# Softmax-scan copies moved from the vector engine to the scalar engine, and the vector engine's per-group schedule re-interleaved

A Trainium2 kernel in raw Bass, reviewed for correctness before it was run.

## The reference

~~~python
import numpy as np
import jax
import jax.numpy as jnp
def _softmax(x, axis=-1):
    return jax.nn.softmax(x, axis=axis)
def _gelu(x):
    return jax.nn.gelu(x, approximate=True)
def _silu(x):
    return jax.nn.silu(x)
def _sigmoid(x):
    return jax.nn.sigmoid(x)
def _layernorm(x, axis=-1, eps=1e-05):
    m = jnp.mean(x, axis=axis, keepdims=True)
    v = jnp.var(x, axis=axis, keepdims=True)
    return (x - m) / jnp.sqrt(v + eps)
def _scatter_add(tgt, idx, src, axis=0):
    return tgt.at[idx].add(src)
def _segment_sum(src, seg, n):
    return jax.ops.segment_sum(src, seg, n)
kernel_name = 'mk_gnn_resnorm_d2_gnn_r8_e5390e'
def setup_inputs(seed: int=0):
    np.random.seed(seed)
    _w = jnp.asarray
    def _rec_inputs():
        import jax
        import jax.numpy as jnp
        _gk = jax.random.key(seed)
        x = -0.000202 + 1 * jax.random.normal(jax.random.fold_in(_gk, 1), (6250, 128), jnp.float32)
        _s = jax.random.randint(jax.random.fold_in(_gk, 2), (100000,), 0, 6250, jnp.int32)
        _d = jax.random.randint(jax.random.fold_in(_gk, 3), (100000,), 0, 6250, jnp.int32)
        _loop = jnp.arange(6250, dtype=jnp.int32)
        src = jnp.concatenate([_s, _d, _loop])
        dst = jnp.concatenate([_d, _s, _loop])
        _o = jnp.argsort(dst, stable=True)
        src = src[_o]
        dst = dst[_o]
        edge_weight = jax.random.uniform(jax.random.fold_in(_gk, 13), (206250,), jnp.float32, 0.0, 1)
        return (x, src, dst, edge_weight)
    x, src, dst, edge_weight = _rec_inputs()
    def _L0_gnn_setup():
        import jax, jax.numpy as jnp
        import numpy as np
        N_NODES = 6250
        N_EDGES = 200000
        IN_CH = 128
        HEAD = 8
        OUT_CH = 16
        LEAKY_ALPHA = 0.3
        key = jax.random.key(seed)
        k1, k2, k3, k4, k5, k6 = jax.random.split(key, 6)
        x = jax.random.normal(k1, (N_NODES, IN_CH), dtype=jnp.float32)
        w1 = jax.random.normal(k2, (IN_CH, HEAD * OUT_CH), dtype=jnp.float32) * (1.0 / np.sqrt(IN_CH))
        w2 = jax.random.normal(k3, (IN_CH, HEAD * OUT_CH), dtype=jnp.float32) * (1.0 / np.sqrt(IN_CH))
        a = jax.random.normal(k4, (1, HEAD * OUT_CH), dtype=jnp.float32) * 0.1
        src = jax.random.randint(k5, (N_EDGES,), 0, N_NODES, dtype=jnp.int32)
        tgt = jax.random.randint(k6, (N_EDGES,), 0, N_NODES, dtype=jnp.int32)
        return {'x': x, 'w1': w1, 'w2': w2, 'a': a, 'src': src, 'tgt': tgt}
    _L0_gnn_all = _L0_gnn_setup()
    _L0_gnn_in = {k: v for k, v in _L0_gnn_all.items() if k in ('w1', 'w2', 'a')}
    del _L0_gnn_all
    def _L1_gnn_setup():
        import jax, jax.numpy as jnp
        import numpy as np
        N_NODES = 1250
        N_EDGES = 80000
        FEAT_DIM = 128
        AGG_STRENGTH = 0.3
        EPS = 1e-08
        key = jax.random.key(seed)
        k1, k2, k3, k4 = jax.random.split(key, 4)
        features = jax.random.normal(k1, (N_NODES, FEAT_DIM), dtype=jnp.float32)
        edge_weights = jax.random.uniform(k2, (N_EDGES,), dtype=jnp.float32)
        src = jax.random.randint(k3, (N_EDGES,), 0, N_NODES, dtype=jnp.int32)
        tgt = jax.random.randint(k4, (N_EDGES,), 0, N_NODES, dtype=jnp.int32)
        edges = jnp.stack([src, tgt], axis=1)
        return {'features': features, 'edge_weights': edge_weights, 'edges': edges}
    _L1_gnn_all = _L1_gnn_setup()
    _L1_gnn_in = {k: v for k, v in _L1_gnn_all.items() if k in ()}
    del _L1_gnn_all
    return {'x': x, 'src': src, 'dst': dst, 'edge_weight': edge_weight, 'L0_gnn_w1': _L0_gnn_in['w1'], 'L0_gnn_w2': _L0_gnn_in['w2'], 'L0_gnn_a': _L0_gnn_in['a']}
def reference(x, src, dst, edge_weight, L0_gnn_w1, L0_gnn_w2, L0_gnn_a):
    import jax
    import jax.numpy as jnp
    def _L0_gnn_ref(x, w1, w2, a, src, tgt):
        import jax, jax.numpy as jnp
        import numpy as np
        N_NODES = 6250
        N_EDGES = 200000
        IN_CH = 128
        HEAD = 8
        OUT_CH = 16
        LEAKY_ALPHA = 0.3
        hi = x[src] @ w1
        hj = x[tgt] @ w2
        e = jax.nn.leaky_relu(hi + hj, negative_slope=LEAKY_ALPHA)
        e = e * a
        logits = e.reshape(-1, HEAD, OUT_CH).sum(axis=-1)
        seg_max = jax.ops.segment_max(logits, tgt, num_segments=N_NODES)
        seg_max = jnp.where(jnp.isfinite(seg_max), seg_max, 0.0)
        exp = jnp.exp(logits - seg_max[tgt])
        seg_sum = jax.ops.segment_sum(exp, tgt, num_segments=N_NODES)
        attn = exp / seg_sum[tgt]
        msg = hi.reshape(-1, HEAD, OUT_CH) * attn[:, :, None]
        out = jax.ops.segment_sum(msg, tgt, num_segments=N_NODES)
        return out.reshape(N_NODES, HEAD * OUT_CH)
    def _L1_gnn_ref(features, edge_weights, edges):
        import jax, jax.numpy as jnp
        import numpy as np
        N_NODES = 1250
        N_EDGES = 80000
        FEAT_DIM = 128
        AGG_STRENGTH = 0.3
        EPS = 1e-08
        n_nodes = features.shape[0]
        src = edges[:, 0]
        tgt = edges[:, 1]
        msgs = features[src] * edge_weights[:, None]
        enhanced = jax.ops.segment_sum(msgs, tgt, num_segments=n_nodes)
        counts = jax.ops.segment_sum(edge_weights, tgt, num_segments=n_nodes)
        counts = jnp.maximum(counts, EPS)
        enhanced = enhanced / counts[:, None]
        mask = (counts > EPS).astype(features.dtype)[:, None]
        a = AGG_STRENGTH
        return features * (1.0 - a * mask) + enhanced * (a * mask)
    edge_index_t = jnp.stack([src, dst], axis=1)
    x = _layernorm(x + _L0_gnn_ref(x, L0_gnn_w1, L0_gnn_w2, L0_gnn_a, src, dst), axis=-1)
    x = _layernorm(x + _L1_gnn_ref(x, edge_weight, edge_index_t), axis=-1)
    return x
_drawn_inputs = setup_inputs
def setup_inputs(seed=0):
    import zlib
    import numpy as np
    out = dict(_drawn_inputs(seed))
    spreads = {}
    factors = {}
    for name, (base, spread) in spreads.items():
        noise = np.random.default_rng([zlib.crc32(name.encode()), seed]).standard_normal(out[name].shape)
        drawn = base * np.exp(spread * noise) if base else spread * noise
        out[name] = jnp.asarray(drawn.astype(out[name].dtype))
    for name, factor in factors.items():
        out[name] = (out[name] * factor).astype(out[name].dtype)
    return out
~~~

## The kernel before

This version passed the check below.

Parts that the change does not touch are left out, as marked.

~~~python
import concourse.bass as bass
from concourse import mybir
from contextlib import ExitStack
def graph_kernel(nc, x, src, dst, edge_weight, w1, w2, a, out):
    fp32, bf16, i32, i16 = mybir.dt.float32, mybir.dt.bfloat16, mybir.dt.int32, mybir.dt.int16
    ALU, ACT, AX = mybir.AluOpType, mybir.ActivationFunctionType, mybir.AxisListType
    ds = bass.ds
    P = 128
    N, C = x.shape
    E = src.shape[0]
    HEADS, CH = 8, 16
    SLOPE, MIX = 0.3, 0.3
    EPS_COUNT, EPS_NORM = 1e-8, 1e-5
    ET, NT = -(-E // P), -(-N // P)
    K = 16
    NG = -(-(ET + NT - 1) // K)
    NS = NG * K
    SM = NS // P
    NA = NT + 1
    B, J = 4, K // 4
    RING = 4
    QW = NS // 4
    FULL_E, TAIL_E = E // P, E % P
    FULL_N, TAIL_N = N // P, N % P
    WX = C + HEADS
    W1 = C + 1
    SLOTS = K + 1
    BIG = 1e30
    NO_NODE = 1000000
    CT = 7
    CHUNKS = NT // CT
    ACT_TILES = 4
    XB = 4
    BLOCKS = -(-NT // XB)
    assert NS % P == 0 and NT % CT == 0 and K * HEADS == P and TAIL_E and TAIL_N
    assert NG % RING == 0 and BLOCKS * XB <= RING * K
    def dram(name, shape, dt):
        return nc.dram_tensor(name, shape, dt, kind="Internal").ap()
# ... lines 39 to 45 left out
    with ctx:
        def sb(name, shape, dt=fp32):
            return ctx.enter_context(nc.sbuf_tensor(name, shape, dt))
        def ps(name, shape=(P, 512), dt=fp32):
            return ctx.enter_context(nc.psum_tensor(name, list(shape), dt))
        def sem(name):
            return ctx.enter_context(nc.semaphore(name))
        def sems(names):
            return [sem(n) for n in names.split()]
        neg_iota = sb("neg_iota", [P, P])
# ... lines 56 to 77 left out
        S = sb("S", [P, RING * K, P])
# ... lines 79 to 84 left out
        ST = sb("ST", [P, 2, B * P])
# ... lines 86 to 107 left out
        TR = 8
# ... lines 109 to 117 left out
        psA = ps("psA")
        psB = ps("psB")
        consts, memsets, fills, fills2 = sems("consts memsets fills fills2")
        w_in, x_in, last_in, rows_made = sems("w_in x_in last_in rows_made")
        pre, w_ready = sems("pre w_ready")
        passed_ready, passed_used, tiles_row, col_ps, col_ready = sems(
            "passed_ready passed_used tiles_row col_ps col_ready")
        xT_ps, xT_sb, h_ps = sems("xT_ps xT_sb h_ps")
        h_sb = sems("h_sb0 h_sb1")
        hi_out = sem("hi_out")
        table_in = [sem(f"table_in{m}") for m in range(TR)]
        tab_ready, tab_ps, tab_out, local_out = sems("tab_ready tab_ps tab_out local_out")
        locals_out, prev_in, starts_out, next_in, through_out = sems(
            "locals_out prev_in starts_out next_in through_out")
        starts_made, through_made, node_tiles_ready = sems("starts_made through_made node_tiles_ready")
        idx_ready, neg_ready = sems("idx_ready neg_ready")
        rows_in = [[sem(f"rows_in{p}{j}") for j in range(J)] for p in range(RING)]
        flags_in = [sem("flags_in0"), sem("flags_in1")]
        square_done, S_ready, ST_ps, ST_sb, U_ready, relu_done, reduced, logits_ready = sems(
            "square_done S_ready ST_ps ST_sb U_ready relu_done reduced logits_ready")
        logitsT, scan1, scan2, rows_ps, rows_sb, scan_up, updown_sb, updown_ps, scan3, scan4, maxT = sems(
            "logitsT scan1 scan2 rows_ps rows_sb scan_up updown_sb updown_ps scan3 scan4 maxT")
        shift1, shift2, below_ready, weights_ready, rescale_ps, rescale_log, rescale_sb, rescaled = sems(
            "shift1 shift2 below_ready weights_ready rescale_ps rescale_log rescale_sb rescaled")
        msg_ready, sums_ps, added = sems("msg_ready sums_ps added")
        idx1_ready, local1_ready, S1_ready, sums1_ps, added1 = sems(
            "idx1_ready local1_ready S1_ready sums1_ps added1")
        rows1_in = [[sem(f"rows1_in{p}{j}") for j in range(J)] for p in range(RING)]
        fin_merged, fin_v, fin_stats, fin_var, fin_std, fin_rs, fin_act, fin_dve = (
            [sem(f"{n}{rnd}") for rnd in range(2)] for n in
            "fin_merged fin_v fin_stats fin_var fin_std fin_rs fin_act fin_dve".split())
        x1_out, out_done, acc1_zero, acc1_odd_zero = sems("x1_out out_done acc1_zero acc1_odd_zero")
        passed_by = {e: sem(f"passed_by_{e}") for e in ("pe", "pool")}
        block = ctx.enter_context(nc.Block())
        def number(G):
            return G[0] * RING + G[1]
        def half(G):
            return G[0] * (RING // 2) + G[1] // 2
        def lap(G):
            return G[0] + G[1] // RING
        def slot(G):
            return G[1] % RING * K
        def parity(G):
            return G[1] % 2
        def near(G, n):
            return G[0], G[1] + n
        def early(G, n):
            return isinstance(G[0], int) and number(G) < n
        def groups(engine, one):
            for g in range(RING):
                one((0, g))
            with engine.Fori(0, NG // RING - 1) as it:
                base = engine.snap(it + 1)
                for step in range(RING):
                    one((base, step))
        def last_group(n=0):
            return 0, NG - 1 + n
        def block_tiles(m):
            return range(m * XB, min(m * XB + XB, NT))
        def merge(engine, c, width, done):
            at = acc[:, c * CT:(c + 1) * CT, :, 0:width]
            engine.tensor_tensor(at[:, :, 0, :], at[:, :, 0, :], at[:, :, 1, :], ALU.add).then_inc(done, 1)
        @block.sync
        def _(sp):
# ... lines 182 to 227 left out
            def flags(G):
                if not early(G, 2):
                    sp.wait_ge(scan4, number(G) - 1)
                part = starts_flat[ds(number(G) * (K * P), K * P + P)]
                for h in range(HEADS):
                    sp.dma_start(starts[h * K:h * K + K, parity(G), 0:P], part[0:K * P].rearrange("(k e) -> k e", e=P)) \
                        .then_inc(flags_in[parity(G)], 16)
                    sp.dma_start(starts[h * K:h * K + K, parity(G), P:P + 1],
                                 part[P:K * P + P].rearrange("(k e) -> k e", e=P)[:, 0:1]).then_inc(flags_in[parity(G)], 16)
                for d in range(2):
                    sp.dma_start(through[0:1, parity(G), d, :, 1 - d:1 - d + K],
                                 through_flat[d:d + 1, ds(number(G) * K, K)].rearrange("o (b k) -> o b k", b=1)
                                 .to_broadcast([1, HEADS, K])).then_inc(flags_in[parity(G)], 16)
            with nc.allow_non_contiguous_dma(reason="the next tile's first element"):
                groups(sp, flags)
# ... lines 243 to 253 left out
        def _(pool):
# ... lines 255 to 258 left out
            pool.iota(tile_no[:, :], [[1, SM]], base=0, channel_multiplier=SM,
                      allow_small_or_imprecise_dtypes=True).then_inc(consts, 1)
            pool.memset(ones_bf[:, :], 1.0).then_inc(consts, 1)
            pool.memset(ident[:, :], 0.0).then_inc(consts, 1)
            pool.wait_ge(consts, 3)
            pool.affine_select(out=ident[:, :], in_=ident[:, :], compare_op=ALU.not_equal, fill=1.0,
                               base=0, pattern=[[-1, P]], channel_multiplier=1).then_inc(consts, 1)
            pool.iota(iota, [[1, NS]], base=0, channel_multiplier=0,
                      allow_small_or_imprecise_dtypes=True).then_inc(consts, 1)
            pool.iota(step_no[:, :], [[P, SM]], base=0, channel_multiplier=1,
                      allow_small_or_imprecise_dtypes=True).then_inc(consts, 1)
            pool.iota(neg_iota[:, :], [[-1, P]], base=0, channel_multiplier=0,
                      allow_small_or_imprecise_dtypes=True).then_inc(consts, 1)
            pool.memset(acc[:, :, :, :], 0.0).then_inc(fills2, 1)
            pool.wait_ge(rows_made, 16 * 12)
# ... lines 274 to 282 left out
            for rnd, (table, width, arrived, ready, used) in enumerate((
                    (hi_rows, WX, rows_in, idx_ready, sums_ps), (x1_rows, C, rows1_in, idx1_ready, sums1_ps))):
                if rnd == 1:
                    for c in range(CHUNKS):
                        pool.wait_ge(added, NS)
                        merge(pool, c, WX, fin_merged[0])
                    pool.wait_ge(fin_merged[0], CHUNKS)
# ... lines 290 to 306 left out
        def _(pe):
# ... lines 308 to 317 left out
            for m in range(max(BLOCKS, SM)):
# ... lines 319 to 326 left out
                if m < BLOCKS:
                    pe.wait_ge(xT_sb, m + 1)
                    pe.wait_ge(w_ready, 2)
                    for i, t in enumerate(block_tiles(m)):
                        if t >= 2:
                            pe.wait_ge(h_sb[t % 2], 2 * (t // 2))
                        pe.matmul(psP[t % 2][:, 0:2 * WX], ST[:, m % 2, i * P:i * P + P],
                                  w12[:, :, :].rearrange("p a w -> p (a w)"), start=True, stop=True).then_inc(h_ps, 1)
                if m == SM - 1:
                    pe.wait_ge(tiles_row, 4)
# ... lines 337 to 340 left out
            for m in range(SM):
# ... lines 342 to 348 left out
                pe.transpose(bank[:, P:2 * P], local_s[:, m, :], ident[:, :])
                pe.transpose(bank[:, 2 * P:3 * P], tables[:, m % TR, 2, :].bitcast(fp32), ident[:, :]).then_inc(tab_ps, 1)
            def turn_S(G, j):
                b = number(G) * J + j
# ... lines 353 to 358 left out
            tile_of = [0] * K
            def node_tiles(G):
                _, values = nc.values_load_multi_w_load_instructions(
                    node_tile_row[0:1, ds(number(G) * K, K)], [mybir.EngineType.PE], min_val=0, max_val=NA - 1,
                    skip_runtime_bounds_check_because="a step's node tile is at most NT")
                tile_of[:] = values
            def spread(G, j):
# ... lines 366 to 372 left out
                U = psU[j % 2]
# ... lines 374 to 378 left out
                for k in range(B):
                    left, tile = ST[:, j % 2, k * P:k * P + P], ds(tile_of[j * B + k], 1)
                    pe.matmul(U[:, k * P:k * P + P], left, hj[:, tile, 0:C], start=False, stop=True, skip_group_check=True)
                    mm = pe.matmul(linear[:, j * B + k, :], left, hj[:, tile, C:WX], start=False, stop=True,
                                   skip_group_check=True)
                mm.then_inc(U_ready, 1)
            def turn_logits(Q):
                q = number(Q)
                pe.wait_ge(logits_ready, q + 1)
                if not early(Q, 1):
                    pe.wait_ge(scan4, q)
                if not early(Q, 2):
                    pe.wait_ge(below_ready, q - 1)
                    pe.sem_inc(passed_by["pe"], 1)
                pe.transpose(psA[:, 0:P], logits[:, slot(Q) // K, :, :].rearrange("p h k -> p (h k)"), ident[:, :]).then_inc(logitsT, 1)
            def turn_ends(Q):
                q = number(Q)
                pe.wait_ge(scan2, q + 1)
                if not early(Q, 2):
                    pe.wait_ge(rescale_log, q - 1)
                pe.transpose(psB[0:1, 0:P], scan_b[:, P - 1:P], ident[:, :])
                pe.transpose(psB[0:1, P:2 * P], scan_b[:, 0:1], ident[:, :]).then_inc(rows_ps, 1)
            def turn_updown(Q):
                pe.wait_ge(updown_sb, number(Q) * 2 + 2)
                pe.sem_inc(passed_by["pe"], 1)
                pe.transpose(psB[:, 256:257], updown[0:1, 0, :], ident[0:1, 0:1])
                pe.transpose(psB[:, 257:258], updown[0:1, 1, :], ident[0:1, 0:1]).then_inc(updown_ps, 1)
            def turn_max(Q):
                pe.wait_ge(scan4, number(Q) + 1)
                if not early(Q, 1):
                    pe.wait_ge(below_ready, number(Q))
                    pe.sem_inc(passed_by["pe"], 1)
                pe.transpose(psA[:, P:2 * P], scan_b[:, :], ident[:, :]).then_inc(maxT, 1)
            def spread_shift(Q, more):
                if more:
                    pe.wait_ge(rows_sb, number(Q) * 3 + 6)
                    pe.sem_inc(passed_by["pe"], 1)
                pe.wait_ge(shift2, number(Q) + 1)
                pe.matmul(psB[:, 264:264 + HEADS], S[0:1, slot(Q), :], shift[0:1, 1, :], start=True, stop=True) \
                    .then_inc(rescale_ps, 1)
            def sums(Q, j):
                pe.wait_ge(msg_ready, number(Q) * J + (j + 1))
                for i in range(2):
                    n = (number(Q) * J + j) * 2 + i
                    if not (early(Q, 1) and j == 0):
                        pe.wait_ge(added, n * 2 - 2)
                    for e in range(2):
                        k = j * B + i * 2 + e
                        mm = pe.matmul(psP[i][:, e * 256:e * 256 + WX], S[:, slot(Q) + k, :], rows[:, slot(Q) + k, :],
                                       start=True, stop=True)
                    mm.then_inc(sums_ps, 1)
            def weave(G, spreads=True, chain=True, middle=True, summing=True):
                H, Q, O, L = (near(G, n) for n in (1, -1, -2, -3))
                for j in range(J):
                    if spreads:
                        if j == 0:
                            node_tiles(G)
# ... lines 436 to 473 left out
        def _(act):
            for m in range(BLOCKS):
                ts = block_tiles(m)
                act.wait_ge(xT_ps, m + 1)
                if m >= 2:
                    act.wait_ge(h_ps, block_tiles(m - 2)[-1] + 1)
                act.activation(ST[:, m % 2, 0:len(ts) * P], (psA, psB)[m % 2][:, 0:len(ts) * P], ACT.Copy).then_inc(xT_sb, 1)
                for i, t in enumerate(ts):
                    if t % 2 == 0:
                        act.wait_ge(h_ps, t + 1)
                        act.activation(rows[:, m * XB + i, :], psP[0][:, 0:WX], ACT.Copy).then_inc(h_sb[0], 1)
                        act.activation(hj[:, t, :], psP[0][:, WX:2 * WX], ACT.Copy).then_inc(h_sb[0], 1)
            def onehot(G, j):
                g = number(G)
                act.wait_ge(neg_ready, g + 1)
                if not early(G, RING):
                    act.wait_ge(sums_ps, g * (2 * J) + (2 * (j + 1) - 2 * RING * J))
                s0 = slot(G) + j * B
                for k in range(B):
                    op = act.activation(S[:, s0 + k, :], neg_iota[:, :], ACT.Square, scale=-1.0,
                                        bias=neg_local_g[:, parity(G), j * B + k:j * B + k + 1])
                op.then_inc(square_done, 1)
                act.wait_ge(square_done, g * J + (j + 1))
                act.activation(S[:, s0:s0 + B, :], S[:, s0:s0 + B, :], ACT.Relu, scale=-1.0, bias=one_col[:, :]).then_inc(S_ready, 1)
            def copy_ST(G, j):
                b = number(G) * J + j
                act.wait_ge(ST_ps, b + 1)
                if not (early(G, 1) and j < 2):
                    act.wait_ge(U_ready, b - 1)
                act.activation(ST[:, j % 2, :], psT[:, :], ACT.Copy).then_inc(ST_sb, 1)
            def exps(Q):
                q = number(Q)
                act.wait_ge(below_ready, q + 1)
                act.activation(rows[:, slot(Q):slot(Q) + K, C:WX].rearrange("p k h -> p h k"),
                               below[:, :].rearrange("p (h k) -> p h k", k=K), ACT.Exp).then_inc(weights_ready, 1)
            def exp_shift(Q):
                act.wait_ge(rescale_log, number(Q) + 1)
                act.activation(rescale[:, parity(Q), :], rescale[:, parity(Q), :], ACT.Exp).then_inc(rescale_sb, 1)
            def weave(G):
                H, O = near(G, 1), near(G, -2)
                copy_ST(G, 1)
                onehot(H, 0)
                copy_ST(G, 2)
                if not early(G, 2):
                    exps(O)
                onehot(H, 1)
                copy_ST(G, 3)
                onehot(H, 2)
                copy_ST(H, 0)
                if not early(G, 2):
                    exp_shift(O)
                onehot(H, 3)
            act.wait_ge(through_made, 2)
            act.wait_ge(starts_out, 32)
            for j in range(J):
                onehot((0, 0), j)
                if j == 0:
                    copy_ST((0, 0), 0)
            groups(act, weave)
            for n in (-1, 0):
                exps(last_group(n))
                exp_shift(last_group(n))
            for rnd in range(2):
                for c in range(CHUNKS + 1):
                    if c < CHUNKS:
                        act.wait_ge(fin_var[rnd], c + 1)
                        act.activation(rstd[:, c % 2, 0, :], mv[:, c % 2, :, 1], ACT.Sqrt, bias=eps_col[:, :]).then_inc(fin_std[rnd], 1)
                    if c >= 1:
                        act.wait_ge(fin_rs[rnd], c)
                        for i in range(ACT_TILES):
                            xt = x_sb[:, (c - 1) * CT + i, :]
                            act.activation(xt, xt, ACT.Identity, bias=rstd[:, (c - 1) % 2, 2, i:i + 1],
                                           scale=rstd[:, (c - 1) % 2, 1, i:i + 1]).then_inc(fin_act[rnd], 1)
        @block.vector
        def _(dve):
            dve.memset(x_sb[:, FULL_N:NT, :], 0.0).then_inc(fills, 1)
            dve.memset(eps_col[:, :], EPS_NORM).then_inc(fills, 1)
            dve.memset(one_col[:, :], 1.0).then_inc(fills, 1)
            dve.memset(small[:, 3, :], -BIG).then_inc(fills, 1)
            dve.memset(up[:, :, :], -BIG).then_inc(fills, 1)
            dve.memset(first_max[:, :, :], -BIG).then_inc(fills, 1)
            dve.wait_ge(last_in, 32)
            dve.wait_ge(consts, 7)
            dve.tensor_scalar(last_tile[:, :], last_dst[:, :], P.bit_length() - 1, None, ALU.logical_shift_right).then_inc(pre, 1)
            dve.wait_ge(pre, 1)
            dve.tensor_tensor(ends_at[:, :], last_tile[:, :], tile_no[:, :], ALU.add).then_inc(pre, 1)
            dve.wait_ge(pre, 2)
            def compare(c):
# ... lines 562 to 571 left out
            for i in range(2):
                dve.tensor_reduce(w12[:, i, C:WX], weighted[:, i * C:i * C + C].rearrange("p (h c) -> p h c", h=HEADS),
                                  AX.X, ALU.add).then_inc(pre, 1)
            dve.wait_ge(pre, 7)
            for i in range(2):
                dve.tensor_scalar(w12[:, i, C:WX], w12[:, i, C:WX], SLOPE, None, ALU.mult).then_inc(w_ready, 1)
            for m in range(max(BLOCKS, SM)):
                if m + 2 < SM:
# ... lines 580 to 584 left out
                if m < BLOCKS:
                    for i, t in enumerate(block_tiles(m)):
                        if t % 2:
                            dve.wait_ge(h_ps, t + 1)
                            dve.tensor_copy(rows[:, m * XB + i, :], psP[1][:, 0:WX]).then_inc(h_sb[1], 1)
                            dve.tensor_copy(hj[:, t, :], psP[1][:, WX:2 * WX]).then_inc(h_sb[1], 1)
            dve.wait_ge(tiles_row, 4)
            dve.tensor_tensor(node_tile_row[:, 0:NS], iota[0:1, :], edge_tile_row, ALU.subtract).then_inc(pre, 1)
            dve.wait_ge(col_ps, 1)
            dve.tensor_copy(edge_tile_col[:, :], psA[:, 0:SM]).then_inc(col_ready, 1)
            dve.tensor_tensor(first_node[:, :], step_no[:, :], psA[:, 0:SM], ALU.subtract).then_inc(pre, 1)
            dve.memset(node_tile_row[:, NS:NS + K], 0).then_inc(node_tiles_ready, 1)
            dve.wait_ge(pre, 8)
# ... lines 598 to 602 left out
            dve.memset(neg_local[:, NS:NS + K], 0.0).then_inc(fills, 1)
            dve.memset(through[:, :, :, :, :], -BIG).then_inc(fills, 1)
            dve.wait_ge(pre, 10)
            def spread_table(m):
# ... lines 607 to 624 left out
            def next_local(G):
                dve.tensor_copy(neg_local_g[:, parity(G), :], neg_local[:, ds(number(G) * K, K)]).then_inc(neg_ready, 1)
            dve.wait_ge(tab_out, SM)
            dve.wait_ge(local_out, SM)
# ... lines 629 to 634 left out
            dve.wait_ge(pre, 11)
            dve.tensor_scalar(prev_s, prev_s, -BIG, None, ALU.mult).then_inc(starts_made, 1)
            dve.wait_ge(starts_made, 1)
            dve.tensor_reduce(first_node[:, :], prev_s[:, :, 1:P], AX.X, ALU.min).then_inc(pre, 1)
            dve.wait_ge(pre, 12)
            dve.tensor_tensor(small[:, 1, :], first_node[:, :], prev_s[:, :, 0], ALU.add).then_inc(through_made, 1)
            dve.wait_ge(next_in, 16)
            dve.tensor_tensor(small[:, 2, :], first_node[:, :], small[:, 0, :], ALU.add).then_inc(through_made, 1)
            def relu(G, j):
                b = number(G) * J + j
                if not (early(G, 1) and j == 0):
                    dve.wait_ge(reduced, b)
                dve.wait_ge(U_ready, b + 1)
                dve.scalar_tensor_tensor(out=weighted[:, :].rearrange("p (k c) -> p k c", k=B),
                                         in0=psU[j % 2][:, :].rearrange("p (k c) -> p k c", k=B), scalar=0.0,
                                         in1=a_relu[:, :].rearrange("p (o c) -> p o c", o=1).to_broadcast([P, B, C]),
                                         op0=ALU.max, op1=ALU.mult).then_inc(relu_done, 1)
            def reduce(G, j):
                dve.wait_ge(relu_done, number(G) * J + (j + 1))
                dve.tensor_reduce(logits[:, slot(G) // K, :, j * B:j * B + B].rearrange("p h k -> p k h"),
                                  weighted[:, :].rearrange("p (k h c) -> p k h c", k=B, h=HEADS), AX.X, ALU.add) \
                    .then_inc(reduced, 1)
            def add_linear(G):
                dve.wait_ge(reduced, number(G) * J + J)
                at = logits[:, slot(G) // K, :, :].rearrange("p h k -> p (h k)")
                dve.tensor_tensor(at, at, psL[:, 0:P], ALU.add).then_inc(logits_ready, 1)
            def flat(t, back=False):
                t = t.rearrange("o h s -> o (h s)")
                return t[:, ::-1] if back else t
            def scan_tiles(Q):
                q = number(Q)
                dve.wait_ge(flags_in[parity(Q)], (half(Q) + 1) * (16 * (2 * HEADS + 2)))
                dve.wait_ge(logitsT, q + 1)
                dve.tensor_tensor_scan(scan_a[:, :], starts[:, parity(Q), 0:P], psA[:, 0:P], -BIG, ALU.add, ALU.max).then_inc(scan1, 1)
                dve.wait_ge(scan1, q + 1)
                dve.tensor_tensor_scan(scan_b[:, ::-1], starts[:, parity(Q), 1:P + 1][:, ::-1], scan_a[:, ::-1], -BIG,
                                       ALU.add, ALU.max).then_inc(scan2, 1)
            def scan_group(Q):
                q = number(Q)
                dve.wait_ge(rows_ps, q + 1)
                dve.tensor_copy(last_max[:, :, 0:1], up[:, :, K:SLOTS]).then_inc(rows_sb, 1)
                dve.tensor_copy(last_max[:, :, 1:SLOTS], psB[0:1, 0:P].rearrange("o (h k) -> o h k", k=K)).then_inc(rows_sb, 1)
                dve.tensor_copy(first_max[:, :, 0:K], psB[0:1, P:2 * P].rearrange("o (h k) -> o h k", k=K)).then_inc(rows_sb, 1)
                dve.wait_ge(rows_sb, q * 3 + 3)
                dve.tensor_tensor_scan(flat(up[:, :, :]), flat(through[0:1, parity(Q), 0]), flat(last_max[:, :, :]), -BIG,
                                       ALU.add, ALU.max).then_inc(scan_up, 1)
                dve.tensor_tensor_scan(flat(down[:, :, :], True), flat(through[0:1, parity(Q), 1], True), flat(first_max[:, :, :], True),
                                       -BIG, ALU.add, ALU.max).then_inc(scan_up, 1)
                dve.wait_ge(scan_up, q * 2 + 2)
                dve.tensor_copy(updown[:, 0, :].rearrange("o (h k) -> o h k", k=K), up[:, :, 0:K]).then_inc(updown_sb, 1)
                dve.tensor_copy(updown[:, 1, :].rearrange("o (h k) -> o h k", k=K), down[:, :, 1:SLOTS]).then_inc(updown_sb, 1)
            def scan_again(Q):
                q = number(Q)
                dve.wait_ge(updown_ps, q + 1)
                dve.tensor_tensor_scan(scan_a[:, :], starts[:, parity(Q), 0:P], psA[:, 0:P], psB[:, 256:257], ALU.add, ALU.max).then_inc(scan3, 1)
                dve.wait_ge(scan3, q + 1)
                dve.tensor_tensor_scan(scan_b[:, ::-1], starts[:, parity(Q), 1:P + 1][:, ::-1], scan_a[:, ::-1], psB[:, 257:258],
                                       ALU.add, ALU.max).then_inc(scan4, 1)
            def subtract_max(Q):
                q = number(Q)
                dve.wait_ge(maxT, q + 1)
                dve.tensor_tensor(shift[:, 0, :], last_max[:, :, 0], psA[0:1, P:2 * P].rearrange("o (h k) -> o h k", k=K)[:, :, 0],
                                  ALU.subtract).then_inc(shift1, 1)
                if not early(Q, 1):
                    dve.wait_ge(weights_ready, q)
                dve.tensor_tensor(below[:, :], logits[:, slot(Q) // K, :, :].rearrange("p h k -> p (h k)"), psA[:, P:2 * P],
                                  ALU.subtract).then_inc(below_ready, 1)
                dve.wait_ge(shift1, q + 1)
                dve.tensor_scalar(shift[:, 1, :], shift[:, 0, :], 0.0, None, ALU.min).then_inc(shift2, 1)
            tile_of = [0] * K
            def node_tiles(G):
                _, values = nc.values_load_multi_w_load_instructions(
                    node_tile_row[0:1, ds(number(G) * K, K)], [mybir.EngineType.DVE], min_val=0, max_val=NA - 1,
                    skip_runtime_bounds_check_because="a step's node tile is at most NT")
                tile_of[:] = values
            def scale_first(Q):
                q = number(Q)
                dve.wait_ge(rescale_sb, q + 1)
                if not early(Q, 1):
                    dve.wait_ge(added, q * K)
                tile = ds(tile_of[0], 1)
                num = acc[:, tile, :, 0:C].rearrange("p o e (h c) -> p (o e) h c", h=HEADS)
                den = acc[:, tile, :, C:WX].rearrange("p o e h -> p (o e) h")
                dve.tensor_tensor(num, num, rescale[:, parity(Q), :].rearrange("p (e h o) -> p e h o", e=1, o=1).to_broadcast([P, 2, HEADS, CH]),
                                  ALU.mult).then_inc(rescaled, 1)
                dve.tensor_tensor(den, den, rescale[:, parity(Q), :].rearrange("p (e h) -> p e h", e=1).to_broadcast([P, 2, HEADS]),
                                  ALU.mult).then_inc(rescaled, 1)
            def messages(Q, j):
                if j == 0:
                    dve.wait_ge(weights_ready, number(Q) + 1)
                s0 = slot(Q) + j * B
                hi = rows[:, s0:s0 + B, 0:C].rearrange("p k (h c) -> p k h c", h=HEADS)
                dve.tensor_tensor(hi, hi, rows[:, s0:s0 + B, C:WX].rearrange("p k (h o) -> p k h o", o=1).to_broadcast([P, B, HEADS, CH]),
                                  ALU.mult).then_inc(msg_ready, 1)
            def add(Q, k, width, summed, done):
                q = number(Q)
                if k % 2 == 0:
                    dve.wait_ge(summed, q * (K // 2) + (k // 2 + 1))
                if not (early(Q, 1) and k < 2):
                    dve.wait_ge(done, q * K + (k - 1))
                at = acc[:, ds(tile_of[k], 1), k % 2, 0:width].rearrange("p o w -> p (o w)")
                dve.tensor_tensor(at, at, psP[k // 2 % 2][:, k % 2 * 256:k % 2 * 256 + width], ALU.add).then_inc(done, 1)
            def weave(G, spreads=True, chain=True, middle=True, summing=True):
                Q, O, L = (near(G, n) for n in (-1, -2, -3))
                if spreads:
                    next_idx(near(G, 3), idx_ready)
                    next_local(near(G, 1))
                for j in range(J):
                    if summing:
                        if j == 0:
                            node_tiles(L)
                            scale_first(L)
                            dve.wait_ge(rescaled, number(L) * 2 + 2)
                        for k in range(j * B, j * B + B):
                            add(L, k, WX, sums_ps, added)
                        if j == 0:
                            messages(L, 3)
                    if j == 1 and middle:
                        subtract_max(O)
                    if j == 1 and chain:
                        scan_tiles(Q)
                    if j == 2 and chain:
                        scan_group(Q)
                    if j == 3 and chain:
                        scan_again(Q)
                    if j == 3 and middle:
                        dve.wait_ge(rescale_ps, number(O) + 1)
                        dve.tensor_copy(rescale[:, parity(O), :], psB[:, 264:264 + HEADS]).then_inc(rescale_log, 1)
                    if j == 2 and middle:
                        messages(O, 0)
                        messages(O, 1)
                    if j == 3 and middle:
                        messages(O, 2)
                    if spreads:
                        relu(G, j)
                        reduce(G, j)
                if spreads:
                    add_linear(G)
            dve.wait_ge(fills2, 1)
            groups(dve, lambda G: weave(G, chain=not early(G, 1), middle=not early(G, 2), summing=not early(G, 3)))
            weave(last_group(1), spreads=False)
            weave(last_group(2), spreads=False, chain=False)
            weave(last_group(3), spreads=False, chain=False, middle=False)
            def final(rnd):
                v = fin_v[rnd]
                ops = 4 if rnd == 0 else 7
                for c in range(CHUNKS + 1):
                    if c < CHUNKS:
                        n = c * ops
                        f, w = fin[:, c % 2], work[:, c % 2]
                        tiles = slice(c * CT, (c + 1) * CT)
                        dve.wait_ge(fin_merged[rnd], c + 1)
                        if rnd == 0:
                            dve.tensor_scalar(f[:, 0], acc[:, tiles, 0, C:WX], 1e-30, None, ALU.max).then_inc(v, 1)
                            dve.wait_ge(v, n + 1)
                            dve.reciprocal(f[:, 1], f[:, 0]).then_inc(v, 1)
# ... lines 791 to 795 left out
                            dve.wait_ge(v, n + 3)
                            dve.tensor_tensor(x_sb[:, tiles, :], x_sb[:, tiles, :], w, ALU.add).then_inc(v, 1)
                        else:
                            count, top, part, inverse, keep, share = acc[:, tiles, 0, C], *(f[:, i, :, 0] for i in range(5))
                            dve.tensor_scalar(top, count, EPS_COUNT, None, ALU.max).then_inc(v, 1)
                            dve.tensor_scalar(part, count, EPS_COUNT, MIX, ALU.is_gt, ALU.mult).then_inc(v, 1)
                            dve.wait_ge(v, n + 2)
                            dve.reciprocal(inverse, top).then_inc(v, 1)
                            dve.tensor_scalar(keep, part, -1.0, 2.0, ALU.mult, ALU.add).then_inc(v, 1)
                            dve.wait_ge(v, n + 4)
                            dve.tensor_tensor(share, inverse, part, ALU.mult).then_inc(v, 1)
# ... lines 807 to 835 left out
            fin_inv = sems("fin_inv0 fin_inv1")
            dve.wait_ge(added, NS)
            final(0)
            dve.memset(acc[:, :, 0, :], 0.0).then_inc(acc1_zero, 1)
# ... lines 840 to 849 left out
            def weave1(G):
                g = number(G)
                next_idx(near(G, 3), idx1_ready)
                dve.tensor_copy(neg_local_g[:, parity(G), :], neg_local[:, ds(g * K, K)]).then_inc(local1_ready, 1)
                dve.tensor_copy(weight_g[:, parity(G), :], weight[:, ds(g * K, K)]).then_inc(local1_ready, 1)
                node_tiles(G)
                dve.wait_ge(local1_ready, g * 2 + 2)
# ... lines 857 to 867 left out
_INS = ["x", "src", "dst", "edge_weight", "L0_gnn_w1", "L0_gnn_w2", "L0_gnn_a"]
def kernel(**inputs):
# ... lines 870 to 875 left out
    for name in _INS:
        v = _np.ascontiguousarray(inputs[name])
        arrays[f"in_{name}"] = v
        args.append(nc.dram_tensor(f"in_{name}", v.shape, _mybir.dt.from_np(v.dtype), kind="ExternalInput").ap())
    args.append(nc.dram_tensor("out_0", inputs["x"].shape, _mybir.dt.float32, kind="ExternalOutput").ap())
# ... lines 881 to 884 left out
~~~

## The change

The change shortens the vector engine's work in the first graph layer. The four small copies around the group-level scan (tile ends out of PSUM, up/down carries) go to the scalar engine, with `ends_ps`, `ends_sb` and `carry_sb` replacing the old row semaphores. The vector stream is cut finer, so that accumulator adds, relu/reduce, the scan halves and messages sit between each other's waits. The load of the node-tile numbers moves to the end of the preceding group's body, so that `scale_first` can start a group at once.

~~~diff
--- before.py
+++ after.py
@@ -134,10 +134,10 @@
         rows_in = [[sem(f"rows_in{p}{j}") for j in range(J)] for p in range(RING)]
         flags_in = [sem("flags_in0"), sem("flags_in1")]
         square_done, S_ready, ST_ps, ST_sb, U_ready, relu_done, reduced, logits_ready = sems(
             "square_done S_ready ST_ps ST_sb U_ready relu_done reduced logits_ready")
-        logitsT, scan1, scan2, rows_ps, rows_sb, scan_up, updown_sb, updown_ps, scan3, scan4, maxT = sems(
-            "logitsT scan1 scan2 rows_ps rows_sb scan_up updown_sb updown_ps scan3 scan4 maxT")
+        logitsT, scan1, scan2, ends_ps, ends_sb, carry_sb, scan_up, updown_sb, updown_ps, scan3, scan4, maxT = sems(
+            "logitsT scan1 scan2 ends_ps ends_sb carry_sb scan_up updown_sb updown_ps scan3 scan4 maxT")
         shift1, shift2, below_ready, weights_ready, rescale_ps, rescale_log, rescale_sb, rescaled = sems(
             "shift1 shift2 below_ready weights_ready rescale_ps rescale_log rescale_sb rescaled")
         msg_ready, sums_ps, added = sems("msg_ready sums_ps added")
         idx1_ready, local1_ready, S1_ready, sums1_ps, added1 = sems(
@@ -396,9 +396,9 @@
                 pe.wait_ge(scan2, q + 1)
                 if not early(Q, 2):
                     pe.wait_ge(rescale_log, q - 1)
                 pe.transpose(psB[0:1, 0:P], scan_b[:, P - 1:P], ident[:, :])
-                pe.transpose(psB[0:1, P:2 * P], scan_b[:, 0:1], ident[:, :]).then_inc(rows_ps, 1)
+                pe.transpose(psB[0:1, P:2 * P], scan_b[:, 0:1], ident[:, :]).then_inc(ends_ps, 1)
             def turn_updown(Q):
                 pe.wait_ge(updown_sb, number(Q) * 2 + 2)
                 pe.sem_inc(passed_by["pe"], 1)
                 pe.transpose(psB[:, 256:257], updown[0:1, 0, :], ident[0:1, 0:1])
@@ -410,9 +410,9 @@
                     pe.sem_inc(passed_by["pe"], 1)
                 pe.transpose(psA[:, P:2 * P], scan_b[:, :], ident[:, :]).then_inc(maxT, 1)
             def spread_shift(Q, more):
                 if more:
-                    pe.wait_ge(rows_sb, number(Q) * 3 + 6)
+                    pe.wait_ge(ends_sb, number(Q) * 2 + 4)
                     pe.sem_inc(passed_by["pe"], 1)
                 pe.wait_ge(shift2, number(Q) + 1)
                 pe.matmul(psB[:, 264:264 + HEADS], S[0:1, slot(Q), :], shift[0:1, 1, :], start=True, stop=True) \
                     .then_inc(rescale_ps, 1)
@@ -505,19 +505,34 @@
                 q = number(Q)
                 act.wait_ge(below_ready, q + 1)
                 act.activation(rows[:, slot(Q):slot(Q) + K, C:WX].rearrange("p k h -> p h k"),
                                below[:, :].rearrange("p (h k) -> p h k", k=K), ACT.Exp).then_inc(weights_ready, 1)
+            def copy_ends(Q):
+                q = number(Q)
+                act.wait_ge(ends_ps, q + 1)
+                if not early(Q, 1):
+                    act.wait_ge(below_ready, q)
+                act.activation(last_max[:, :, 1:SLOTS], psB[0:1, 0:P].rearrange("o (h k) -> o h k", k=K), ACT.Copy).then_inc(ends_sb, 1)
+                act.activation(first_max[:, :, 0:K], psB[0:1, P:2 * P].rearrange("o (h k) -> o h k", k=K), ACT.Copy).then_inc(ends_sb, 1)
+            def copy_updown(Q):
+                act.wait_ge(scan_up, number(Q) * 2 + 2)
+                act.activation(updown[:, 0, :].rearrange("o (h k) -> o h k", k=K), up[:, :, 0:K], ACT.Copy).then_inc(updown_sb, 1)
+                act.activation(updown[:, 1, :].rearrange("o (h k) -> o h k", k=K), down[:, :, 1:SLOTS], ACT.Copy).then_inc(updown_sb, 1)
             def exp_shift(Q):
                 act.wait_ge(rescale_log, number(Q) + 1)
                 act.activation(rescale[:, parity(Q), :], rescale[:, parity(Q), :], ACT.Exp).then_inc(rescale_sb, 1)
             def weave(G):
-                H, O = near(G, 1), near(G, -2)
+                H, Q, O = near(G, 1), near(G, -1), near(G, -2)
                 copy_ST(G, 1)
                 onehot(H, 0)
                 copy_ST(G, 2)
                 if not early(G, 2):
                     exps(O)
+                if not early(G, 1):
+                    copy_ends(Q)
                 onehot(H, 1)
+                if not early(G, 1):
+                    copy_updown(Q)
                 copy_ST(G, 3)
                 onehot(H, 2)
                 copy_ST(H, 0)
                 if not early(G, 2):
@@ -529,11 +544,14 @@
                 onehot((0, 0), j)
                 if j == 0:
                     copy_ST((0, 0), 0)
             groups(act, weave)
-            for n in (-1, 0):
-                exps(last_group(n))
-                exp_shift(last_group(n))
+            exps(last_group(-1))
+            copy_ends(last_group())
+            copy_updown(last_group())
+            exp_shift(last_group(-1))
+            exps(last_group())
+            exp_shift(last_group())
             for rnd in range(2):
                 for c in range(CHUNKS + 1):
                     if c < CHUNKS:
                         act.wait_ge(fin_var[rnd], c + 1)
@@ -660,37 +678,36 @@
                 dve.tensor_tensor(at, at, psL[:, 0:P], ALU.add).then_inc(logits_ready, 1)
             def flat(t, back=False):
                 t = t.rearrange("o h s -> o (h s)")
                 return t[:, ::-1] if back else t
-            def scan_tiles(Q):
+            def scan_tiles(Q, back):
                 q = number(Q)
-                dve.wait_ge(flags_in[parity(Q)], (half(Q) + 1) * (16 * (2 * HEADS + 2)))
-                dve.wait_ge(logitsT, q + 1)
-                dve.tensor_tensor_scan(scan_a[:, :], starts[:, parity(Q), 0:P], psA[:, 0:P], -BIG, ALU.add, ALU.max).then_inc(scan1, 1)
-                dve.wait_ge(scan1, q + 1)
-                dve.tensor_tensor_scan(scan_b[:, ::-1], starts[:, parity(Q), 1:P + 1][:, ::-1], scan_a[:, ::-1], -BIG,
-                                       ALU.add, ALU.max).then_inc(scan2, 1)
+                if not back:
+                    dve.wait_ge(flags_in[parity(Q)], (half(Q) + 1) * (16 * (2 * HEADS + 2)))
+                    dve.wait_ge(logitsT, q + 1)
+                    dve.tensor_tensor_scan(scan_a[:, :], starts[:, parity(Q), 0:P], psA[:, 0:P], -BIG, ALU.add, ALU.max).then_inc(scan1, 1)
+                else:
+                    dve.wait_ge(scan1, q + 1)
+                    dve.tensor_tensor_scan(scan_b[:, ::-1], starts[:, parity(Q), 1:P + 1][:, ::-1], scan_a[:, ::-1], -BIG,
+                                           ALU.add, ALU.max).then_inc(scan2, 1)
+            def carry(Q):
+                dve.tensor_copy(last_max[:, :, 0:1], up[:, :, K:SLOTS]).then_inc(carry_sb, 1)
             def scan_group(Q):
-                q = number(Q)
-                dve.wait_ge(rows_ps, q + 1)
-                dve.tensor_copy(last_max[:, :, 0:1], up[:, :, K:SLOTS]).then_inc(rows_sb, 1)
-                dve.tensor_copy(last_max[:, :, 1:SLOTS], psB[0:1, 0:P].rearrange("o (h k) -> o h k", k=K)).then_inc(rows_sb, 1)
-                dve.tensor_copy(first_max[:, :, 0:K], psB[0:1, P:2 * P].rearrange("o (h k) -> o h k", k=K)).then_inc(rows_sb, 1)
-                dve.wait_ge(rows_sb, q * 3 + 3)
+                dve.wait_ge(carry_sb, number(Q) + 1)
+                dve.wait_ge(ends_sb, number(Q) * 2 + 2)
                 dve.tensor_tensor_scan(flat(up[:, :, :]), flat(through[0:1, parity(Q), 0]), flat(last_max[:, :, :]), -BIG,
                                        ALU.add, ALU.max).then_inc(scan_up, 1)
                 dve.tensor_tensor_scan(flat(down[:, :, :], True), flat(through[0:1, parity(Q), 1], True), flat(first_max[:, :, :], True),
                                        -BIG, ALU.add, ALU.max).then_inc(scan_up, 1)
-                dve.wait_ge(scan_up, q * 2 + 2)
-                dve.tensor_copy(updown[:, 0, :].rearrange("o (h k) -> o h k", k=K), up[:, :, 0:K]).then_inc(updown_sb, 1)
-                dve.tensor_copy(updown[:, 1, :].rearrange("o (h k) -> o h k", k=K), down[:, :, 1:SLOTS]).then_inc(updown_sb, 1)
-            def scan_again(Q):
+            def scan_again(Q, back):
                 q = number(Q)
-                dve.wait_ge(updown_ps, q + 1)
-                dve.tensor_tensor_scan(scan_a[:, :], starts[:, parity(Q), 0:P], psA[:, 0:P], psB[:, 256:257], ALU.add, ALU.max).then_inc(scan3, 1)
-                dve.wait_ge(scan3, q + 1)
-                dve.tensor_tensor_scan(scan_b[:, ::-1], starts[:, parity(Q), 1:P + 1][:, ::-1], scan_a[:, ::-1], psB[:, 257:258],
-                                       ALU.add, ALU.max).then_inc(scan4, 1)
+                if not back:
+                    dve.wait_ge(updown_ps, q + 1)
+                    dve.tensor_tensor_scan(scan_a[:, :], starts[:, parity(Q), 0:P], psA[:, 0:P], psB[:, 256:257], ALU.add, ALU.max).then_inc(scan3, 1)
+                else:
+                    dve.wait_ge(scan3, q + 1)
+                    dve.tensor_tensor_scan(scan_b[:, ::-1], starts[:, parity(Q), 1:P + 1][:, ::-1], scan_a[:, ::-1], psB[:, 257:258],
+                                           ALU.add, ALU.max).then_inc(scan4, 1)
             def subtract_max(Q):
                 q = number(Q)
                 dve.wait_ge(maxT, q + 1)
                 dve.tensor_tensor(shift[:, 0, :], last_max[:, :, 0], psA[0:1, P:2 * P].rearrange("o (h k) -> o h k", k=K)[:, :, 0],
@@ -700,8 +717,11 @@
                 dve.tensor_tensor(below[:, :], logits[:, slot(Q) // K, :, :].rearrange("p h k -> p (h k)"), psA[:, P:2 * P],
                                   ALU.subtract).then_inc(below_ready, 1)
                 dve.wait_ge(shift1, q + 1)
                 dve.tensor_scalar(shift[:, 1, :], shift[:, 0, :], 0.0, None, ALU.min).then_inc(shift2, 1)
+            def copy_shift(Q):
+                dve.wait_ge(rescale_ps, number(Q) + 1)
+                dve.tensor_copy(rescale[:, parity(Q), :], psB[:, 264:264 + HEADS]).then_inc(rescale_log, 1)
             tile_of = [0] * K
             def node_tiles(G):
                 _, values = nc.values_load_multi_w_load_instructions(
                     node_tile_row[0:1, ds(number(G) * K, K)], [mybir.EngineType.DVE], min_val=0, max_val=NA - 1,
@@ -735,40 +755,68 @@
                 at = acc[:, ds(tile_of[k], 1), k % 2, 0:width].rearrange("p o w -> p (o w)")
                 dve.tensor_tensor(at, at, psP[k // 2 % 2][:, k % 2 * 256:k % 2 * 256 + width], ALU.add).then_inc(done, 1)
             def weave(G, spreads=True, chain=True, middle=True, summing=True):
                 Q, O, L = (near(G, n) for n in (-1, -2, -3))
+                def adds(j, i):
+                    if summing:
+                        add(L, j * B + 2 * i, WX, sums_ps, added)
+                        add(L, j * B + 2 * i + 1, WX, sums_ps, added)
+                if summing:
+                    scale_first(L)
                 if spreads:
                     next_idx(near(G, 3), idx_ready)
                     next_local(near(G, 1))
-                for j in range(J):
-                    if summing:
-                        if j == 0:
-                            node_tiles(L)
-                            scale_first(L)
-                            dve.wait_ge(rescaled, number(L) * 2 + 2)
-                        for k in range(j * B, j * B + B):
-                            add(L, k, WX, sums_ps, added)
-                        if j == 0:
-                            messages(L, 3)
-                    if j == 1 and middle:
-                        subtract_max(O)
-                    if j == 1 and chain:
-                        scan_tiles(Q)
-                    if j == 2 and chain:
-                        scan_group(Q)
-                    if j == 3 and chain:
-                        scan_again(Q)
-                    if j == 3 and middle:
-                        dve.wait_ge(rescale_ps, number(O) + 1)
-                        dve.tensor_copy(rescale[:, parity(O), :], psB[:, 264:264 + HEADS]).then_inc(rescale_log, 1)
-                    if j == 2 and middle:
-                        messages(O, 0)
-                        messages(O, 1)
-                    if j == 3 and middle:
-                        messages(O, 2)
-                    if spreads:
-                        relu(G, j)
-                        reduce(G, j)
+                if summing:
+                    dve.wait_ge(rescaled, number(L) * 2 + 2)
+                adds(0, 0)
+                if summing:
+                    messages(L, 3)
+                adds(0, 1)
+                if spreads:
+                    relu(G, 0)
+                adds(1, 0)
+                if spreads:
+                    reduce(G, 0)
+                if middle:
+                    subtract_max(O)
+                if chain:
+                    scan_tiles(Q, False)
+                adds(1, 1)
+                if chain:
+                    scan_tiles(Q, True)
+                    carry(Q)
+                if spreads:
+                    relu(G, 1)
+                adds(2, 0)
+                if spreads:
+                    reduce(G, 1)
+                if middle:
+                    messages(O, 0)
+                if chain:
+                    scan_group(Q)
+                adds(2, 1)
+                if spreads:
+                    relu(G, 2)
+                if middle:
+                    messages(O, 1)
+                if spreads:
+                    reduce(G, 2)
+                adds(3, 0)
+                if chain:
+                    scan_again(Q, False)
+                adds(3, 1)
+                if chain:
+                    scan_again(Q, True)
+                if middle:
+                    copy_shift(O)
+                if spreads:
+                    relu(G, 3)
+                if middle:
+                    messages(O, 2)
+                if spreads:
+                    reduce(G, 3)
+                if middle:
+                    node_tiles(O)
                 if spreads:
                     add_linear(G)
             dve.wait_ge(fills2, 1)
             groups(dve, lambda G: weave(G, chain=not early(G, 1), middle=not early(G, 2), summing=not early(G, 3)))
~~~

## The check

The check is the build for the chip, then a run in the instruction-level simulator with its race detector on. The run must end, and the outputs must be finite and agree with the reference within bounds. The ways it can end:

A. it passes
B. a data race: two accesses to the same memory (SBUF, PSUM or DRAM) that nothing orders, a PSUM bank conflict among them
C. a semaphore race: a wait that different increments can meet, or an increment or clear that is not ordered with a wait and can change what the wait sees
D. deadlock or hang: instructions wait on each other for ever, whether the build finds the cycle, the simulator stops, or the run times out
E. NaN or inf turns up in an output or on the way
F. wrong values: finite, but they differ from the reference by more than the check allows
G. a read of memory that was never written or still holds another tile's data, or an access out of bounds
H. the build refuses the kernel: no space, an operand or instruction that the hardware rules do not allow, or a check of the builder such as low-precision accumulation
I. the chip stops the program with an error

## The review, before the run

**PSUM bank `psB`.** PE writes it in `turn_ends`, `spread_shift` and `turn_updown`. ACT now reads it in `copy_ends`; DVE reads it in `scan_again` and `copy_shift`. By the Trainium skill's PSUM page, any two engines in one bank and quadrant collide, even read against read.
- `turn_ends(Q)` waits `scan2 >= q+1`, which follows `scan_again(q-1)` in DVE order. It also waits `rescale_log >= q-1`, so `copy_shift(q-2)` is done. No DVE read overlaps `copy_ends(Q)`.
- `spread_shift(O, more)` waits `ends_sb >= 2(q-1)+4 = 2q+2`, so both ACT copies are finished.
- `copy_shift(O)` waits on that matmul. `turn_updown` waits `updown_sb`, which ACT raises after `copy_ends`. Closed.

**Bank `psA`.** `subtract_max(O)` still precedes `scan_tiles(Q, False)` on DVE and waits `maxT`. Unchanged.

**`last_max`, `first_max`.**
- ACT writes columns 1..16 of `last_max` while DVE's `carry` may write column 0. The bytes are disjoint, though strided into each other.
- `carry(Q)` follows `subtract_max(O)`, the last reader of column 0, which has already waited on `shift1`.
- `copy_ends` waits `below_ready >= q`, so that read is over before ACT writes. The earlier scan's reads are covered by `copy_updown(O)`'s wait on `scan_up`.

**`up`, `down`, `updown`.** DVE no longer waits on `scan_up` itself. `scan_again` waits `updown_ps`, behind PE, `updown_sb`, ACT and `scan_up`. The next `carry` and `scan_group` are therefore ordered.

**Counts per group.** `ends_sb` 2, `updown_sb` 2, `scan_up` 2, `carry_sb` 1, each with one incrementing engine. Waits `2q+2`, `2q+4` and `q+1` fit. The ACT tail covers groups NG-2 and NG-1 once each.

**Deadlock.** ACT now blocks in `copy_updown(Q)` before `copy_ST(G,3)`. DVE reaches `scan_group(Q)` needing adds 8 and 9, hence PE's `sums(L,2)`. That is safe if PE issues it before `spread(G,3)`, as a per-`j` loop would. `sums(L,3)` needs only adds up to 11, so `scan_again(Q, False)` before adds 14 and 15 is safe.

**`weighted`, `scan_a`, `scan_b`.** `relu` still waits for the preceding `reduce`. The split scans keep their `scan1` and `scan3` waits.

**`tile_of` on DVE: the place that deserves the least trust.** Before, `node_tiles(L)` ran in the same body as its users. Now `scale_first(L)` and the adds use what the previous body's `node_tiles(O)` left in the Python list. As group numbers this matches: O of body g-1 is g-3, which is L of body g.

`groups`, however, unrolls four bodies and traces the other four once inside `engine.Fori(0, NG // RING - 1)`. `tile_of[:] = values` is a trace-time assignment.
- When loop step 0 is traced, the list holds the values loaded in the unrolled body `(0, 3)`, which are group 1's tiles.
- Step 3's load rebinds the list after step 0's instructions already exist. Nothing copies step 3's registers into those step 0 reads.

With N=6250 and E=206250: ET=1612, NT=49, NG=104, so the loop makes 25 trips.
- Trip 1, step 0 is G=4, L=1: correct.
- Trip 2 is G=8, L=5, still addressing group 1's tiles. The same happens for L=9, 13, …, 97.
- That is 24 of 104 groups rescaled and added into the wrong accumulator, with group 1 lying early in the node range, probably in tile 0.

The proper nodes lose those edges from numerator and denominator. Everything stays finite, because rescale factors are at most 1 and the denominator is clamped at 1e-30. Semaphore counts do not depend on the tile, so nothing hangs. Steps 1 to 3 and the tail bodies use values loaded just before them in trace order.

The only escape is a register allocator that hands step 3's load the same sixteen registers in the same order. No line requests that. Holding these values across the loop also raises register pressure slightly.

Chances: A 24%, B 5%, C 2%, D 6%, E 1%, F 57%, G 2%, H 3%, I 0%.

Forecast: F

## The result

The version gave wrong values.

~~~text
output 0 (6250, 128): relative error 1.000e-01 (under 2e-2 is asked for); farthest at (2964, 42): -2.255544900894165 for 0.05060097202658653
~~~

## The repair

A later version passed the same check. Against the failing version:

~~~diff
--- before.py
+++ after.py
@@ -755,27 +755,27 @@
                 at = acc[:, ds(tile_of[k], 1), k % 2, 0:width].rearrange("p o w -> p (o w)")
                 dve.tensor_tensor(at, at, psP[k // 2 % 2][:, k % 2 * 256:k % 2 * 256 + width], ALU.add).then_inc(done, 1)
             def weave(G, spreads=True, chain=True, middle=True, summing=True):
                 Q, O, L = (near(G, n) for n in (-1, -2, -3))
                 def adds(j, i):
                     if summing:
                         add(L, j * B + 2 * i, WX, sums_ps, added)
                         add(L, j * B + 2 * i + 1, WX, sums_ps, added)
                 if summing:
+                    messages(L, 3)
+                    node_tiles(L)
                     scale_first(L)
                 if spreads:
                     next_idx(near(G, 3), idx_ready)
                     next_local(near(G, 1))
                 if summing:
                     dve.wait_ge(rescaled, number(L) * 2 + 2)
                 adds(0, 0)
-                if summing:
-                    messages(L, 3)
                 adds(0, 1)
                 if spreads:
                     relu(G, 0)
                 adds(1, 0)
                 if spreads:
                     reduce(G, 0)
                 if middle:
                     subtract_max(O)
                 if chain:
@@ -808,20 +808,18 @@
                     scan_again(Q, True)
                 if middle:
                     copy_shift(O)
                 if spreads:
                     relu(G, 3)
                 if middle:
                     messages(O, 2)
                 if spreads:
                     reduce(G, 3)
-                if middle:
-                    node_tiles(O)
                 if spreads:
                     add_linear(G)
             dve.wait_ge(fills2, 1)
             groups(dve, lambda G: weave(G, chain=not early(G, 1), middle=not early(G, 2), summing=not early(G, 3)))
             weave(last_group(1), spreads=False)
             weave(last_group(2), spreads=False, chain=False)
             weave(last_group(3), spreads=False, chain=False, middle=False)
             def final(rnd):
                 v = fin_v[rnd]
~~~

## Which parts matter

Each of these was run through the same check:

- only the part of the repair at lines 764 to 764 (from `scale_first(L)`) of the failing version: gave wrong values ("output 0 (6250, 128): relative error 3.401e-02 (under 2e-2 is asked for); farthest at (181, 110): 0.594219982624054 for 1.0165809392929077")
- only the part of the repair at lines 771 to 772 (from `if summing:`) of the failing version: deadlocked ("DeadlockException: Deadlock detected! / simulate(): machine quiescent with 5 timeline(s) still parked — deadlock: /   core 0 I-11410: parked on SemWait { wait: SyncWait { sync_type: semaphore, id: 179, ant_name: Some("scan4"), wait_mode: sem_ge_reg, wait_value: None, wait_reg: Some("SP_tmp_207") }, receive_overhead_ns: 0 }")
- only the part of the repair at lines 817 to 818 (from `if middle:`) of the failing version: gave wrong values ("output 0 (6250, 128): relative error 2.004e-01 (under 2e-2 is asked for); farthest at (2322, 53): 1.4568920135498047 for 2.6498730182647705")
- the repair without its part at lines 764 to 764 (from `scale_first(L)`) of the failing version: deadlocked ("DeadlockException: Deadlock detected! / simulate(): machine quiescent with 5 timeline(s) still parked — deadlock: /   core 0 I-10188: parked on SemWait { wait: SyncWait { sync_type: semaphore, id: 179, ant_name: Some("scan4"), wait_mode: sem_ge_reg, wait_value: None, wait_reg: Some("SP_tmp_207") }, receive_overhead_ns: 0 }")
- the repair without its part at lines 771 to 772 (from `if summing:`) of the failing version: gave wrong values ("output 0 (6250, 128): relative error 3.401e-02 (under 2e-2 is asked for); farthest at (181, 110): 0.594219982624054 for 1.0165809392929077")
- the repair without its part at lines 817 to 818 (from `if middle:`) of the failing version: passed the check

## Why

The fault is where the DVE stream takes its node-tile numbers from. `node_tiles` ends in `tile_of[:] = values`, a Python assignment made while the kernel is traced. The new `weave` calls `node_tiles(O)` near its end, and the next traced body reads that list in `scale_first(L)` and `add`. By group number this fits: O of one body is L of the next.

`groups` breaks the fit. It traces four bodies outright, then four once inside `engine.Fori(0, NG // RING - 1)`. When loop step 0 is traced, the list holds the registers that body `(0, 3)` loaded for its O, group 1. Step 3's load rebinds the list only after step 0's instructions exist.

With ET = 1612, NT = 49 and NG = 104 the loop makes 25 trips. Step 0 has L = 1, 5, 9, …, 97. The first is right; on the other 24 step 0 still reads the registers of group 1's load. Those groups rescale and add into the wrong `acc` tiles, while their own nodes lose the sums and miss the rescale. Waits and counts do not depend on the tile, so the run ends; rescale factors of at most 1 and the clamped denominator keep the values finite.

The report fits. On average (206250 edges over 6250 nodes, 33 each) node 2964 begins near edge 97812, edge tile 764. Its node tile is 23, so its step is about 787, in group 49 (steps 784 to 799), one of the 24. The actual edge order is not shown, so this is an estimate.

The cure is `node_tiles(L)` ahead of `scale_first(L)`, in the hunk at line 764. The load is then traced in the same body as its readers, with that body's group number, and repeats on every trip.

The runs of parts:
- Without lines 817 to 818 the repair passes. The leftover `node_tiles(O)` is harmless once each body loads for itself; removing it is clean-up.
- Lines 817 to 818 alone leave the `weave` bodies no load, so `tile_of` stays `[0] * K` and all groups go to tile 0: 2.004e-01, worse than 1.000e-01.
- Lines 764 and 771 to 772 together move `messages(L, 3)`. With only the addition, it runs twice, multiplies `rows` in place twice and raises `msg_ready` five times a group against waits for four: 3.401e-02, with or without 817 to 818.
- With only the removal it never runs and `msg_ready` rises three times a group. In body G = 4 (L = 1), DVE code order has `adds(2, 0)` before `messages(O, 0)`. `adds(2, 0)` waits on `sums_ps` from PE's `sums(1, 2)`, which waits for `msg_ready` 7. DVE has raised 6 and raises the next only after `adds(2, 0)`. SP's parked `scan4` wait follows, since `scan_again` comes later on DVE.

So the two halves of the move must go together, but those failures come from splitting it. By the code, the old place of `messages(L, 3)`, after `adds(0, 0)`, breaks no count.

Not settled: `node_tiles(L)` added alone, with `messages(L, 3)` left in place, was not run; by the code it is the smallest repair. Nor is it shown whether the stale registers still held group 1's tiles or had been reused, or whether the doubled multiply or the extra `msg_ready` gives 3.401e-02.

## On a chip

Yes, by the code: which registers the step 0 instructions take their tile numbers from is fixed in the program built for the chip, so it too would accumulate those groups into the wrong tiles, and nothing in the code would report it. Nothing shown ran on a chip.

## The review in hindsight

The review was right in letter and cause. The deciding step was to read `tile_of[:] = values` as a trace-time assignment and set it against `groups`: "Step 3's load rebinds the list after step 0's instructions already exist." Matching group numbers (O of one body equals L of the next) are no proof. The review went on to ask which traced body step 0 follows, and found the unrolled `(0, 3)`, not step 3 of the previous trip.

The arithmetic holds: 25 trips, L = 1 correct, 24 groups wrong. The estimate for node 2964 puts it in group 49, which is on the review's list of 9, 13, …, 97. It also gave the correct reason for finite values and no hang. The 24% left for a pass rested on an allocator reusing the same registers in the same order, which no line asks for. No real flaw shows.

## What to carry to other kernels

When a load of runtime values moves into the preceding body of a software pipeline, check what the Python name holds when the first body inside a dynamic loop is traced. A register handle meant to cross the back edge through a Python list is the one bound before the loop on every trip, even when the group numbers match on paper. Keep the load in the same traced body as its readers: with that load in place this kernel passed, whether or not the old one remained. When a counted operation moves, take its removal and its insertion as one edit, since either half alone broke the `msg_ready` count here.
